# A change to a kernel

A Trainium2 kernel in raw Bass. Each change is traced through the code before it is run; then its result is given, and at the end why.

## The inputs

From the reference program:

~~~python
kernel_name = 'mk_seq_postln_d2_jaxref_r4_2f2ebc'
~~~

The reference program's inputs, by name, type and shape:

~~~text
L0_attn_x: float32 [8, 512, 256]
L0_attn_past_kv: float32 [16, 16, 16]
L0_attn_W_qkv: float32 [256, 768]
L0_attn_gn_weight: float32 [16]
L0_attn_gn_bias: float32 [16]
L0_ffn_W_fc: float32 [1024, 256]
L0_ffn_ln_w: float32 [1024]
L0_ffn_ln_b: float32 [1024]
L0_ffn_W_proj: float32 [256, 1024]
L1_attn_Wq: float32 [256, 256]
L1_attn_Wk: float32 [256, 256]
L1_attn_Wv: float32 [256, 256]
L1_attn_lambda_params: float32 [4]
L1_attn_g1: float32 [256]
L1_attn_g2: float32 [16]
L1_attn_g3: float32 [256]
L1_attn_W1: float32 [256, 256]
L1_attn_W2: float32 [256, 256]
L1_ffn_w_router: float32 [256, 8]
L1_ffn_wi: float32 [8, 256, 1024]
L1_ffn_wo: float32 [8, 1024, 256]
~~~

## The kernel

This version passes the check below. Parts that the changes do not touch are left out, as marked.

~~~python
from contextlib import ExitStack
import numpy as np
import concourse.bass as bass
from concourse import mybir
F32 = mybir.dt.float32
F32R = mybir.dt.float32r
BF16 = mybir.dt.bfloat16
I32 = mybir.dt.int32
U32 = mybir.dt.uint32
ALU = mybir.AluOpType
ACT = mybir.ActivationFunctionType
AX = mybir.AxisListType
P = 128
BATCH, SEQ, DIM = 8, 512, 256
TOKENS = BATCH * SEQ
TILES = TOKENS // P
TPB = SEQ // P
KD = DIM // P
HEADS, HD = 16, 16
HPK = P // HD
HID = 1024
NH = HID // P
LN_EPS = 1e-5
# ... lines 24 to 33 left out
EXPERTS, CAP, TOPK, MGROUPS = 8, 160, 2, 2
TPG = TILES // MGROUPS
ROWS = MGROUPS * CAP
SLOTS = EXPERTS * ROWS
# ... lines 38 to 71 left out
class Signal:
    def __init__(self, net, ctx, name, head=0):
        self.sem = ctx.enter_context(net.nc.semaphore(name))
        self.head = head
        net.signals.append(self.sem)
        if head:
            net.nc.sync.sem_inc(self.sem, head)
    def after(self, count):
        return count + self.head
class Steps:
    def __init__(self, sem):
        self.sem, self.base, self.k = sem, 0, 0
    def done(self, more=0):
        self.k += more
        return self.base + self.k
    def enter(self, i, per):
        self.entry, self.per = self.base + self.k, per
        self.base, self.k = self.entry + i * per, 0
    def leave(self, times):
        assert self.k == self.per, (self.k, self.per)
        self.base, self.k = self.entry + times * self.per, 0
class Net:
    def __init__(self, nc, ctx, args):
        self.nc, self.args, self.ctx = nc, args, ctx
        self.sb = lambda name, shape, dt=F32: ctx.enter_context(nc.sbuf_tensor(name, shape, dt))
        self.passed = ctx.enter_context(nc.semaphore("passed"))
        self.passed_act = ctx.enter_context(nc.semaphore("passed_act"))
        self.passed_pool = ctx.enter_context(nc.semaphore("passed_pool"))
# ... lines 100 to 104 left out
        self.ye_dram = nc.dram_tensor("ye_dram", [SLOTS + 1, DIM], F32).ap()
# ... lines 106 to 108 left out
        self.idx_back = self.sb("idx_back", [P, TILES, TOPK], U32)
# ... lines 110 to 124 left out
def retention(net, ctx):
    nc, a = net.nc, net.args
    def sb(name, shape, dt=F32):
        return ctx.enter_context(nc.sbuf_tensor("r_" + name, shape, dt))
    def ps(name, shape):
        return ctx.enter_context(nc.psum_tensor("r_" + name, shape, F32))
    def sig(name, head=0):
        return Signal(net, ctx, "r_" + name, head)
# ... lines 133 to 138 left out
    two = range(2)
# ... lines 140 to 168 left out
    w_in = sig("w_in")
    x_in = [sig(f"x_in{i}") for i in range(4)]
# ... lines 171 to 208 left out
        for dst, src in ((gnw, "L0_attn_gn_weight"), (gnb, "L0_attn_gn_bias")):
# ... lines 210 to 238 left out
        steps = Steps(pool_step.sem)
# ... lines 240 to 321 left out
    def _(pe):
# ... lines 323 to 391 left out
        def mix_of(b, t, r):
            i = b * TPB + t
            pe.wait_ge(s_taken.sem, s_taken.after(4 * i + r + 1))
            for g in range(4):
                half, rows = g // 2, slice(32 * r, 32 * r + 32)
                cols = slice(half * P + 32 * r, half * P + 32 * r + 32)
# ... lines 398 to 401 left out
        def update(b, t):
            i = b * TPB + t
            if t < TPB - 1:
# ... lines 405 to 407 left out
                for half in range(KD):
                    cols = slice(half * P, (half + 1) * P)
# ... lines 410 to 457 left out
    def _(dve):
        steps = Steps(dve_step.sem)
# ... lines 460 to 528 left out
        def add_rows(b, t):
            i = b * TPB + t
            dve.wait_ge(back_made.sem, back_made.after(i + 1))
            dve.wait_ge(x_kept.sem, x_kept.after(i + 1))
            dve.tensor_tensor(y1[t][:, :], pB[t % 2], flat(i), ALU.add).then_inc(back_taken.sem, 1)
            dve.wait_ge(back_taken.sem, back_taken.after(i + 1))
            dve.bn_stats(bst[:, t, :], y1[t][:, :]).then_inc(steps.sem, 1)
            dve.wait_ge(steps.sem, steps.done(1))
            dve.sem_inc(net.passed, 1)
            dve.bn_aggr(mv[:, t, :], bst[:, t, :]).then_inc(mv_ready.sem, 1)
        def norm_rows(b, t):
            i = b * TPB + t
            dve.wait_ge(rstd_ready.sem, rstd_ready.after(i + 1))
            dve.tensor_scalar(flat(i), y1[t][:, :], mv[:, t, 0:1], rstd[:, t:t + 1], ALU.subtract, ALU.mult)
# ... lines 543 to 574 left out
def rstd_of(pool, steps, out, var, eps, net, scale=1.0):
    pool.sem_inc(net.passed_pool, 1)
    pool.tensor_scalar(out, var, scale, eps, ALU.mult, ALU.add).then_inc(steps.sem, 1)
    pool.wait_ge(steps.sem, steps.done(1))
    return pool.tensor_tensor(out, out, net.table["minushalf"][:, 0:out.shape[1]], ALU.pow)
def staggered(eng, count, front, back, steps=None, per=0):
    front(0, 0)
    with eng.Fori(0, count // 2 - 1) as i:
        if steps:
            steps.enter(i, per)
        for p in range(2):
            front(2 * i + p + 1, (p + 1) % 2)
            back(2 * i + p, p)
        if steps:
            steps.leave(count // 2 - 1)
    front(count - 1, 1)
    back(count - 2, 0)
    back(count - 1, 1)
def batches(eng, body, steps=None, per=0):
    body(0, 0, False, True)
    with eng.Fori(0, BATCH // 2 - 1) as i:
        if steps:
            steps.enter(i, 2 * per)
        for p in range(2):
            body(2 * i + 1 + p, 1 - p, True, True)
        if steps:
            steps.leave(BATCH // 2 - 1)
    body(BATCH - 1, 1, True, False)
def tile_of(net, i):
    return net.x_res[:, bass.ds(i, 1), :].rearrange("p a d -> p (a d)")
class Phase:
    def __init__(self, net, ctx, prefix):
        self.net, self.ctx, self.prefix = net, ctx, prefix
    def sb(self, name, shape, dt=F32):
        return self.ctx.enter_context(self.net.nc.sbuf_tensor(f"{self.prefix}_{name}", shape, dt))
    def ps(self, name, shape):
        return self.ctx.enter_context(self.net.nc.psum_tensor(f"{self.prefix}_{name}", shape, F32))
    def sig(self, name, head=0):
        return Signal(self.net, self.ctx, f"{self.prefix}_{name}", head)
def prepare(net, ctx):
    nc, a = net.nc, net.args
    ph = Phase(net, ctx, "w")
# ... lines 617 to 653 left out
    def _(dve):
        steps = Steps(step.sem)
# ... lines 656 to 675 left out
        for n, (_, dst) in enumerate(banks):
            dve.wait_ge(turned.sem, turned.after(n + 1))
            src = pT[n % 2][:, :, :]
            if len(dst.shape) == 3:
                src = src.rearrange("p (k m) n -> p k (m n)", k=KD)
            else:
                src = src.rearrange("p k n -> p (k n)")
# ... lines 683 to 719 left out
def ternary_ffn(net, ctx):
    nc = net.nc
    ph = Phase(net, ctx, "f")
    two, four = range(2), range(4)
# ... lines 724 to 731 left out
    yst, ymv, yrs = ph.sb("yst", [P, TPB, 6]), ph.sb("ymv", [P, TPB, 2]), ph.sb("yrs", [P, TPB])
# ... lines 733 to 740 left out
    rows_ready, yrs_ready, step, pool_step = ph.sig("rows_ready", 1), ph.sig("yrs_ready"), ph.sig("step"), ph.sig("pool_step")
# ... lines 742 to 744 left out
    def _(pool):
        steps = Steps(pool_step.sem)
# ... lines 747 to 758 left out
        def add(b, p, c):
# ... lines 760 to 766 left out
        def body(b, p, before, behind):
            if before:
                base(b - 1)
            for c in range(1, NH):
                if c == 7 and before:
                    outer(b - 1)
                add(b, p, c)
                if c == 1 and before:
                    inner(b - 1)
# ... lines 776 to 780 left out
    def _(act):
# ... lines 782 to 798 left out
        def body(b, p, before, behind):
            for c in range(NH):
                gelu(b, c)
                if c or before:
                    square(b if c else b - 1, (c - 1) % NH)
                if behind:
                    if c == 0:
                        act.sem_inc(net.passed_act, 1)
                        copy(b + 1)
                    if c in (4, 6):
                        take(b + 1, 1 - p, (c - 4) // 2)
# ... lines 810 to 815 left out
    def _(pe):
# ... lines 817 to 833 left out
        def down(b, c):
            n = NH * b + c
            pe.wait_ge(split.sem, split.after(n + 1))
            for t in range(TPB):
                if c == 0:
                    pe.wait_ge(y_taken.sem, y_taken.after(TPB * b + t + 1 - TPB))
                out, cols = pY[:, t, 0:DIM + 2], slice(t * P, (t + 1) * P)
# ... lines 841 to 851 left out
        def body(b, p, before, behind):
            for c in range(NH):
                up(b, p, c)
                if c >= 2:
                    down(b, c - 2)
                elif before:
                    down(b - 1, c + NH - 2)
                    if c == 1:
                        sums(b - 1, 1 - p)
                if behind and c in (3, 5):
                    turn(b + 1, 1 - p, (c - 3) // 2)
# ... lines 863 to 869 left out
    def _(dve):
        steps = Steps(step.sem)
# ... lines 872 to 895 left out
        def rows(b, t):
# ... lines 897 to 899 left out
            dve.scalar_tensor_tensor(out=y[:, t, :], in0=y[:, t, :], scalar=rs[:, t:t + 1], in1=xb[:, t, :],
                                     op0=ALU.mult, op1=ALU.add).then_inc(steps.sem, 1)
            dve.wait_ge(steps.sem, steps.done(1))
            dve.bn_stats(yst[:, t, :], y[:, t, :]).then_inc(steps.sem, 1)
            dve.wait_ge(steps.sem, steps.done(1))
            dve.sem_inc(net.passed, 1)
# ... lines 906 to 908 left out
        def norm(b):
            dve.wait_ge(yrs_ready.sem, yrs_ready.after(b + 1))
            for t in range(TPB):
                dve.tensor_scalar(tile_of(net, b * TPB + t), y[:, t, :], ymv[:, t, 0:1], yrs[:, t:t + 1], ALU.subtract, ALU.mult)\
                    .then_inc(steps.sem, 1)
            dve.wait_ge(steps.sem, steps.done(TPB))
        def body(b, p, before, behind):
            for c in range(NH):
                divide(b, c)
                if before:
                    if c == 1:
                        take(b - 1)
                    if 3 <= c < 7:
                        rows(b - 1, c - 3)
                    if c == 7:
                        norm(b - 1)
                if behind and c in (4, 6):
                    low(b + 1, 1 - p, (c - 4) // 2)
# ... lines 927 to 933 left out
def attention_inputs(net, ctx):
    nc, a = net.nc, net.args
    ph = Phase(net, ctx, "q")
    two = range(2)
# ... lines 938 to 955 left out
    ex_free, stored = ph.sig("ex_free", 2), [ph.sig(f"stored{i}", 16 * 3) for i in two]
# ... lines 957 to 964 left out
    def _(sp):
# ... lines 966 to 968 left out
        def store(b, p):
            sp.wait_ge(third_ready.sem, third_ready.after(ITEMS * b + ITEMS))
            for n in range(3):
                sp.dma_start(net.qkv_dram[n, :, bass.ds(b * TPB, TPB), :, :, :].rearrange("(k p) t g s w -> p k (t g s w)", p=P),
                             res[p][n][:, :, :, :, :, :].rearrange("p k t g s w -> p k (t g s w)"))\
                    .then_inc(stored[p].sem, 16)
        with sp.Fori(0, BATCH // 2) as i:
            for p in two:
                store(2 * i + p, p)
        for p in two:
            sp.wait_ge(stored[p].sem, stored[p].after(48 * BATCH // 2))
    @block.gpsimd
    def _(pool):
        steps = Steps(pool_step.sem)
# ... lines 983 to 995 stand in the diff
        act.wait_ge(lam_ready.sem, lam_ready.after(1))
        nc.scalar.activation(lmb[:, 2:4], lmb[:, 0:2], ACT.Exp).then_inc(exp_lam.sem, 1)
        def front(b, p):
            xn_free = b + 1 - 2
            if not isinstance(b, int) or b >= 2:
                act.wait_ge(turned.sem, turned.after(xn_free))
                act.sem_inc(net.passed_act, 1)
# ... lines 1003 to 1008 stand in the diff
                ins = nc.scalar.activation(xn[p][:, t, :], tile_of(net, b * TPB + t), ACT.Copy, scale=rs[p][:, t:t + 1])
            ins.then_inc(xn_ready.sem, 1)
        def second(b, p, n):
# ... lines 1012 to 1018 stand in the diff
                act.wait_ge(ex_free.sem, ex_free.after(m + 1 - 2))
                nc.scalar.activation(ex[n % 2][:, :], pE[n % 2][:, :], ACT.Exp)
# ... lines 1021 to 1029 stand in the diff
            pe.wait_ge(xn_ready.sem, xn_ready.after(b + 1))
            if not (isinstance(b, int) and b == 0):
                pe.wait_ge(xT_ready.sem, xT_ready.after(b))
            for k in range(KD):
# ... lines 1034 to 1040 stand in the diff
                if n < 4:
                    if not (first and n < 2):
                        pe.wait_ge(e_taken.sem, e_taken.after(4 * b + n - 1))
                    out, made = pE[n % 2], e_made
                else:
                    if not first:
                        pe.wait_ge(v_taken.sem, v_taken.after(2 * b + n - 4 - 1))
                    out, made = pV[n % 2], v_made
# ... lines 1049 to 1055 stand in the diff
        dve.wait_ge(par_in.sem, par_in.after(32))
# ... lines 1057 to 1059 left out
        dve.tensor_tensor(lmb[:, 0:1], lmb[:, 2:3], lmb[:, 3:4], ALU.subtract).then_inc(steps.sem, 1)
        dve.wait_ge(steps.sem, steps.done(1))
        dve.tensor_scalar(lmb[:, 0:1], lmb[:, 0:1], LAMBDA_INIT, 1.0, ALU.add, ALU.add).then_inc(steps.sem, 1)
        dve.wait_ge(steps.sem, steps.done(1))
        dve.tensor_scalar(lmb[:, 1:2], net.table["firsthalf"], lmb[:, 0:1], 1.0, ALU.mult, ALU.add).then_inc(steps.sem, 1)
        dve.wait_ge(steps.sem, steps.done(1))
        dve.tensor_tensor(lmb[:, 1:2], lmb[:, 1:2], lmb[:, 0:1], ALU.subtract).then_inc(steps.sem, 1)
# ... lines 1067 to 1069 left out
        def front(b, p):
            dve.wait_ge(turned.sem, turned.after(b + 1))
            for k in range(KD):
                ins = dve.tensor_scalar(xT[p][:, k, :], pX[k][:, :], g1[:, k:k + 1], None, ALU.mult)
            ins.then_inc(xT_ready.sem, 1)
        def third(b, p, n):
# ... lines 1076 to 1082 stand in the diff
                dst = full[n % 3][:, :, :, :].rearrange("p t g w -> p (t g w)")
                if n < 4:
                    dve.wait_ge(e_taken.sem, e_taken.after(4 * b + n + 1))
                    dve.scalar_tensor_tensor(out=rl[n % 2][:, :], in0=ex[n % 2][:, :], scalar=1.0, in1=rl[n % 2][:, :],
                                             op0=ALU.min, op1=ALU.add).then_inc(steps.sem, 1)
# ... lines 1088 to 1091 left out
                if n < 2:
                    ins = dve.tensor_scalar(dst, rl[n % 2][:, :], 1.0, qscale[:, :], ALU.subtract, ALU.mult)
                elif n < 4:
                    ins = dve.tensor_scalar(dst, rl[n % 2][:, :], 1.0, None, ALU.subtract)
# ... lines 1096 to 1101 left out
                    dve.wait_ge(v_taken.sem, v_taken.after(2 * b + n - 4 + 1))
# ... lines 1103 to 1111 stand in the diff
    two = range(2)
# ... lines 1113 to 1130 left out
        ph.sig(n, 4) for n in ("a_made", "o_made", "first_ready", "rest_ready", "second_ready", "third_ready"))
    o_taken, w_made, w_act, w_dve = (ph.sig(n, 4) for n in ("o_taken", "w_made", "w_act", "w_dve"))
    squared, sums_ready, root_ready, scaled, es_ready, er_ready = (
        ph.sig(n) for n in ("squared", "sums_ready", "root_ready", "scaled", "es_ready", "er_ready"))
# ... lines 1135 to 1139 left out
    def _(sp):
# ... lines 1141 to 1145 left out
        def rows(dst, src, u, s, diagonal, sig):
            for j in range(GROUPS):
                to = dst[j * HD:(j + 1) * HD, j * HD:(j + 1) * HD, :, :] if diagonal else dst[j * HD:(j + 1) * HD, :, :, :]
                sp.dma_start(to.rearrange("p h s w -> p h (s w)"),
                             src[:, :, bass.ds(u * GROUPS + j, 1), s, :, :].rearrange("e h t s w -> e (h t) (s w)")).then_inc(sig.sem, 16)
# ... lines 1151 to 1164 left out
    def _(pool):
        pool.memset(vb[:, :, :, :].rearrange("p a s b -> p (a s b)"), 0.0).then_inc(cleared_v.sem, 1)
        def split(u, c):
# ... lines 1168 to 1170 left out
            pool.tensor_tensor(rest[c % 2][:, :, :], rest[c % 2][:, :, :], at[c % 2][:, 0, :, :], ALU.subtract).then_inc(rest_ready.sem, 1)
            pool.wait_ge(second_ready.sem, second_ready.after(n + 1))
            pool.tensor_tensor(at[c % 2][:, 2, :, :], rest[c % 2][:, :, :], at[c % 2][:, 1, :, :], ALU.subtract).then_inc(third_ready.sem, 1)
# ... lines 1174 to 1277 left out
        steps = Steps(step.sem)
# ... lines 1279 to 1341 left out
def attention_mlp(net, ctx):
    nc, a = net.nc, net.args
    ph = Phase(net, ctx, "m")
    two = range(2)
# ... lines 1346 to 1352 left out
    yst, ymv, yrs = ph.sb("yst", [P, TPB, 6]), ph.sb("ymv", [P, TPB, 2]), ph.sb("yrs", [P, TPB])
# ... lines 1354 to 1357 left out
    w_in, copied, turned, aT_ready = (ph.sig(n) for n in ("w_in", "copied", "turned", "aT_ready"))
    h_made, gelued, y_made, y_taken = ph.sig("h_made"), ph.sig("gelued"), ph.sig("y_made", 2), ph.sig("y_taken", 2)
    s_ready, mv_ready, yrs_ready, xn_ready = (ph.sig(n) for n in ("s_ready", "mv_ready", "yrs_ready", "xn_ready"))
# ... lines 1361 to 1369 left out
    def _(pool):
        steps = Steps(pool_step.sem)
# ... lines 1372 to 1376 left out
        def body(b, p, before, behind):
            if behind:
                base(b + 1, 1 - p)
            pool.wait_ge(mv_ready.sem, mv_ready.after(b + 1))
            rstd_of(pool, steps, yrs[:, :], ymv[:, :, 1], LN_EPS, net).then_inc(yrs_ready.sem, 1)
# ... lines 1382 to 1384 left out
    def _(pe):
# ... lines 1386 to 1425 left out
        def body(b, p, before, behind):
            if before:
                turn_x(b - 1, 0)
            if behind:
                turn(b + 1)
            down(b)
            if before:
                turn_x(b - 1, 1)
            if behind:
                up(b + 1)
            if before:
                logits(b - 1)
# ... lines 1438 to 1444 left out
    def _(act):
        def copy(b):
            act.sem_inc(net.passed_act, 1)
# ... lines 1448 to 1464 left out
        def body(b, p, before, behind):
            if behind:
                copy(b + 1)
            if before:
                take_x(b - 1, 0)
            if behind:
                take(b + 1)
            if before:
                take_x(b - 1, 1)
            if behind:
                gelu(b + 1)
# ... lines 1476 to 1482 left out
    def _(dve):
        steps = Steps(step.sem)
        def rows(b, p):
            dve.wait_ge(s_ready.sem, s_ready.after(b + 1))
            for h in two:
                dve.wait_ge(y_made.sem, y_made.after(2 * b + h + 1))
                dve.tensor_tensor(y[:, 2 * h:2 * h + 2, :], pY[h][:, :, :], s[p][:, 2 * h:2 * h + 2, :], ALU.add).then_inc(y_taken.sem, 1)
            for t in range(TPB):
                if t % 2 == 0:
                    dve.wait_ge(y_taken.sem, y_taken.after(2 * b + t // 2 + 1))
                ins = dve.bn_stats(yst[:, t, :], y[:, t, :])
            ins.then_inc(steps.sem, 1)
            dve.wait_ge(steps.sem, steps.done(1))
            dve.sem_inc(net.passed, 1)
            for t in range(TPB):
                ins = dve.bn_aggr(ymv[:, t, :], yst[:, t, :])
            ins.then_inc(mv_ready.sem, 1)
        def norm(b):
            dve.wait_ge(yrs_ready.sem, yrs_ready.after(b + 1))
            dve.wait_ge(z_turned.sem, z_turned.after(2 * b))
            for t in range(TPB):
                ins = dve.tensor_scalar(xn[:, t, :], y[:, t, :], ymv[:, t, 0:1], yrs[:, t:t + 1], ALU.subtract, ALU.mult)
            ins.then_inc(xn_ready.sem, 1)
            for t in range(TPB):
                ins = dve.tensor_scalar(tile_of(net, b * TPB + t), y[:, t, :], ymv[:, t, 0:1], yrs[:, t:t + 1], ALU.subtract, ALU.mult)
            ins.then_inc(steps.sem, 1)
            dve.wait_ge(steps.sem, steps.done(1))
        def keep_logits(b):
            dve.wait_ge(l_made.sem, l_made.after(b + 1))
            dve.tensor_copy(net.lg[:, bass.ds(b * TPB, TPB), :], pL[:, :, :]).then_inc(l_taken.sem, 1)
        def body(b, p, before, behind):
            rows(b, p)
            norm(b)
            if before:
                keep_logits(b - 1)
        batches(dve, body, steps, 2)
        keep_logits(BATCH - 1)
# ... lines 1520 to 1525 stand in the diff
    m1 = ph.sb("m1", [P, TILES])
    big = [P, MGROUPS, TOPK, TPG, EXPERTS]
# ... lines 1528 to 1530 left out
    idx_out = ph.sb("idx_out", big[:-1], U32)
    zeros = ph.sb("zeros", [P, SLOTS // P * DIM])
    pP, pN = ph.ps("pP", [P, 512]), ph.ps("pN", [P, 512])
    shifted, exped, mask_ready, counted, idx_ready, step, cleared = (
        ph.sig(n) for n in ("shifted", "exped", "mask_ready", "counted", "idx_ready", "step", "cleared"))
    zero_ready, sent = ph.sig("zero_ready"), ph.sig("sent")
    def flat(t):
        return t[:, :, :, :, :].rearrange("p g k t e -> p (g k t e)")
    nc.all_engine_barrier()
# ... lines 1540 to 1545 stand in the diff
        sp.wait_ge(cleared.sem, cleared.after(32))
    @block.gpsimd
    def _(pool):
        pool.wait_ge(idx_ready.sem, idx_ready.after(1))
        pool.wait_ge(cleared.sem, cleared.after(32))
        for g in range(MGROUPS):
            for k in range(TOPK):
                for t in range(TPG):
                    pool.indirect_dma_start(net.xe_dram[:, :], bass.IndirectOffsetOnAxis(ap=idx_out[:, g, k, t:t + 1], axis=0),
                                            net.x_res[:, g * TPG + t, :], None, bounds_check=SLOTS - 1, oob_is_err=False)\
                        .then_inc(sent.sem, 16)
        pool.wait_ge(sent.sem, sent.after(16 * MGROUPS * TOPK * TPG))
# ... lines 1558 to 1567 left out
    def _(dve):
        dve.memset(zeros[:, :], 0.0).then_inc(zero_ready.sem, 1)
        steps = Steps(step.sem)
        def each(x):
            return x[:, :].rearrange("p (t a) -> p t a", a=1).broadcast_to([P, TILES, EXPERTS])
        dve.tensor_reduce(m1[:, :], lg[:, :, :], AX.X, ALU.max).then_inc(steps.sem, 1)
        dve.wait_ge(steps.sem, steps.done(1))
        dve.tensor_tensor(lg[:, :, :], lg[:, :, :], each(m1), ALU.subtract).then_inc(shifted.sem, 1)
        dve.wait_ge(exped.sem, exped.after(1))
        dve.tensor_reduce(m1[:, :], pr[:, :, :], AX.X, ALU.add).then_inc(steps.sem, 1)
# ... lines 1578 to 1582 left out
        first = net.table["first"].rearrange("p (a e) -> p a e", a=1).broadcast_to([P, TILES, EXPERTS])
        mview = mask[:, :, :, :, :]
        for k in range(TOPK):
            gate = net.gates[:, k, :]
            dve.tensor_reduce(gate, pr[:, :, :], AX.X, ALU.max).then_inc(steps.sem, 1)
            dve.wait_ge(steps.sem, steps.done(1))
            dve.tensor_tensor(s8[:, :, :], pr[:, :, :], gate.rearrange("p (t a) -> p t a", a=1).broadcast_to([P, TILES, EXPERTS]), ALU.is_equal).then_inc(steps.sem, 1)
# ... lines 1590 to 1598 left out
            dve.scalar_tensor_tensor(out=pr[:, :, :], in0=tmp[:, :, :], scalar=-2.0, in1=pr[:, :, :], op0=ALU.mult, op1=ALU.add).then_inc(steps.sem, 1)
            dve.wait_ge(steps.sem, steps.done(1))
        dve.sem_inc(mask_ready.sem, 1)
# ... lines 1602 to 1606 left out
        src, dist = 0, 1
        av = [t[:, :, :, :, :].rearrange("p g k t e -> p g (k t) e") for t in acc]
        while dist < TOPK * TPG:
            dve.tensor_copy(av[1 - src][:, :, 0:dist, :], av[src][:, :, 0:dist, :]).then_inc(steps.sem, 1)
            dve.wait_ge(steps.sem, steps.done(1))
            dve.tensor_tensor(av[1 - src][:, :, dist:, :], av[src][:, :, dist:, :], av[src][:, :, 0:TOPK * TPG - dist, :], ALU.add).then_inc(steps.sem, 1)
            dve.wait_ge(steps.sem, steps.done(1))
            src, dist = 1 - src, 2 * dist
        dve.tensor_tensor(flat(acc[src]), flat(acc[src]), flat(tot), ALU.subtract).then_inc(steps.sem, 1)
        dve.wait_ge(steps.sem, steps.done(1))
        dve.tensor_tensor(flat(pos), pP[:, :], flat(acc[src]), ALU.add).then_inc(steps.sem, 1)
# ... lines 1618 to 1624 left out
        dve.tensor_reduce(f4(posk), f5(pos), AX.X, ALU.add).then_inc(steps.sem, 1)
        dve.wait_ge(steps.sem, steps.done(1))
        base = net.table["base"].rearrange("p (a e) -> p a e", a=1).broadcast_to([P, MGROUPS * TOPK * TPG, EXPERTS])
        dve.tensor_tensor(f5(pos), f5(mask), base, ALU.mult).then_inc(steps.sem, 1)
        dve.wait_ge(steps.sem, steps.done(1))
        dve.tensor_reduce(f4(row), f5(pos), AX.X, ALU.add).then_inc(steps.sem, 1)
        dve.wait_ge(steps.sem, steps.done(1))
        for g in range(MGROUPS):
            r = row[:, g, :, :].rearrange("p k t -> p (k t)")
            dve.scalar_tensor_tensor(out=r, in0=r, scalar=float(g * CAP - 1), in1=posk[:, g, :, :].rearrange("p k t -> p (k t)"),
                               op0=ALU.add, op1=ALU.add).then_inc(steps.sem, 1)
# ... lines 1636 to 1638 left out
        dve.tensor_scalar(f4(idxf), f4(row), float(SLOTS), None, ALU.subtract).then_inc(steps.sem, 1)
# ... lines 1640 to 1642 left out
        dve.tensor_scalar(f4(idxf), f4(idxf), float(SLOTS), None, ALU.add).then_inc(steps.sem, 1)
        dve.wait_ge(steps.sem, steps.done(1))
        dve.tensor_copy(idx_out[:, :, :, :].rearrange("p g k t -> p (g k t)"), f4(idxf)).then_inc(steps.sem, 1)
        dve.wait_ge(steps.sem, steps.done(1))
# ... lines 1647 to 1658 stand in the diff
    yo = [ph.sb(f"yo{i}", [P, 3, DIM]) for i in two]
# ... lines 1660 to 1670 stand in the diff
    def _(sp):
        def front(e, p):
            if later(e, 2):
# ... lines 1674 to 1681 stand in the diff
                    sp.wait_ge(d_act.sem, d_act.after(2 * e + 1))
                elif r == 1:
                    sp.wait_ge(d_dve.sem, d_dve.after(e + 1))
                else:
                    sp.wait_ge(d_act.sem, d_act.after(2 * e + 2))
                sp.dma_start(net.ye_dram[bass.ds(e * ROWS + r0, n), :], yo[p][0:n, r, :]).then_inc(stored[p].sem, 16)
        staggered(sp, EXPERTS, front, back)
        for p in two:
            sp.wait_ge(stored[p].sem, stored[p].after(48 * EXPERTS // 2))
    @block.tensor
    def _(pe):
        def front(e, p):
            pe.wait_ge(x_in[p].sem, x_in[p].after(48 * (e // 2 + 1) if isinstance(e, int) else 24 * (e - p) + 48))
            if later(e, 1):
                pe.wait_ge(xT_ready.sem, xT_ready.after(e))
            for k in range(KD):
# ... lines 1698 to 1704 stand in the diff
                if later(e, 1) or c >= 4:
                    pe.wait_ge((h_act, h_dve)[c % 2].sem, (h_act, h_dve)[c % 2].after(4 * e + c // 2 - 1))
# ... lines 1707 to 1712 stand in the diff
                if r == 2:
                    pe.wait_ge(d_act.sem, d_act.after(2 * e + 1))
                elif later(e, 1):
                    pe.wait_ge((d_act if r == 0 else d_dve).sem, (d_act if r == 0 else d_dve).after(2 * e if r == 0 else e))
# ... lines 1717 to 1723 stand in the diff
            for c in range(0, NH, 2):
                act.wait_ge(h_made.sem, h_made.after(NH * e + c + 1))
                nc.scalar.activation(hT[p][:, c, :], pH[c % 4][:, :], ACT.Relu).then_inc(h_act.sem, 1)
            act.wait_ge(stored[p].sem, stored[p].after(48 * (e // 2) if isinstance(e, int) else 24 * (e - p)))
            for r in (0, 2):
                n = RTILES[r][1]
                act.wait_ge(d_made.sem, d_made.after(3 * e + r + 1))
                nc.scalar.activation(yo[p][0:n, r, :], pD[0][0:n, :], ACT.Copy).then_inc(d_act.sem, 1)
        staggered(act, EXPERTS, lambda e, p: None, back)
    @block.vector
    def _(dve):
        def front(e, p):
            dve.wait_ge(turned.sem, turned.after(e + 1))
# ... lines 1737 to 1750 stand in the diff
    NB = 4
    idx = [ph.sb(f"idx{i}", [P, TOPK], U32) for i in range(NB)]
    ya = [[ph.sb(f"ya{k}{i}", [P, DIM]) for k in range(TOPK)] for i in range(NB)]
    y, yo = ([ph.sb(f"{n}{i}", [P, DIM]) for i in range(NB)] for n in ("y", "yo"))
    yst, ymv, yrs = ([ph.sb(f"{n}{i}", [P, w]) for i in range(NB)] for n, w in (("yst", 6), ("ymv", 2), ("yrs", 1)))
    gathered = [ph.sig(f"gathered{i}") for i in range(NB)]
    stored = [ph.sig(f"stored{i}", 16) for i in range(NB)]
    ya_used, ymv_ready, yrs_ready, normed, step, pool_step, ones_ready = (
        ph.sig(n, h) for n, h in (("ya_used", NB), ("ymv_ready", 0), ("yrs_ready", 0), ("normed", NB), ("step", 0),
# ... lines 1760 to 1762 left out
    block = ctx.enter_context(nc.Block())
    @block.gpsimd
    def _(pool):
        steps = Steps(pool_step.sem)
        with pool.Fori(0, TILES // NB) as b:
            steps.enter(b, NB * 2)
            for t in range(NB):
                i = b * NB + t
                pool.wait_ge(ya_used.sem, ya_used.after(i + 1 - NB))
                cols = net.idx_back[:, bass.ds(i, 1), :].rearrange("p a k -> p (a k)")
                pool.tensor_copy(idx[t][:, :], cols).then_inc(steps.sem, 1)
                pool.wait_ge(steps.sem, steps.done(1))
                pool.sem_inc(net.passed_pool, 1)
                for k in range(TOPK):
                    pool.indirect_dma_start(ya[t][k][:, :], None, net.ye_dram[:, :],
                                            bass.IndirectOffsetOnAxis(ap=idx[t][:, k:k + 1], axis=0),
                                            bounds_check=SLOTS, oob_is_err=False).then_inc(gathered[t].sem, 16)
            for t in range(NB):
                i = b * NB + t
                pool.wait_ge(ymv_ready.sem, ymv_ready.after(i + 1))
                rstd_of(pool, steps, yrs[t][:, :], ymv[t][:, 1:2], LN_EPS, net).then_inc(yrs_ready.sem, 1)
            steps.leave(TILES // NB)
    @block.vector
    def _(dve):
        steps = Steps(step.sem)
        with dve.Fori(0, TILES // NB) as b:
            steps.enter(b, 3 * NB)
            for t in range(NB):
                i = b * NB + t
                dve.wait_ge(gathered[t].sem, gathered[t].after(32 * (b + 1)))
                dve.wait_ge(normed.sem, normed.after(i + 1 - NB))
                src = tile_of(net, i)
                for k in range(TOPK):
                    gate = net.gates[:, k, bass.ds(i, 1)]
                    ins = dve.scalar_tensor_tensor(out=y[t][:, :], in0=ya[t][k][:, :], scalar=gate, in1=src, op0=ALU.mult, op1=ALU.add)
                    ins.then_inc(steps.sem, 1)
                    dve.wait_ge(steps.sem, steps.done(1))
                    src = y[t][:, :]
                dve.sem_inc(ya_used.sem, 1)
                dve.bn_stats(yst[t][:, :], y[t][:, :]).then_inc(steps.sem, 1)
                dve.wait_ge(steps.sem, steps.done(1))
                dve.sem_inc(net.passed, 1)
                dve.bn_aggr(ymv[t][:, :], yst[t][:, :]).then_inc(ymv_ready.sem, 1)
            for t in range(NB):
                i = b * NB + t
                dve.wait_ge(yrs_ready.sem, yrs_ready.after(i + 1))
                dve.wait_ge(stored[t].sem, stored[t].after(16 * b))
                dve.tensor_scalar(yo[t][:, :], y[t][:, :], ymv[t][:, 0:1], yrs[t][:, :], ALU.subtract, ALU.mult)\
                    .then_inc(normed.sem, 1)
            steps.leave(TILES // NB)
    @block.sync
    def _(sp):
        with sp.Fori(0, TILES // NB) as b:
            for t in range(NB):
                i = b * NB + t
                sp.wait_ge(normed.sem, normed.after(i + 1))
                sp.dma_start(out_rows[bass.ds(i, 1), :, :].rearrange("a p d -> (a p) d"), yo[t][:, :]).then_inc(stored[t].sem, 16)
        for s in stored:
            sp.wait_ge(s.sem, s.after(16 * TILES // NB))
PHASES = [prepare, retention, ternary_ffn, attention_inputs, per_token_attention, attention_mlp, route, experts, combine]
FINAL = True
def program(nc, args, out, phases=len(PHASES), shown=False):
    with ExitStack() as whole:
        net = Net(nc, whole, args)
        net.out = out
        for phase in PHASES[:phases]:
            net.signals = []
# ... lines 1830 to 1835 left out
            for sem in net.signals:
# ... lines 1837 to 1839 left out
        if shown:
            with ExitStack() as ctx:
                done = ctx.enter_context(nc.semaphore("shown"))
                block = ctx.enter_context(nc.Block())
                src = net.att_res if shown == "att" else net.x_res
                @block.sync
                def _(sp):
                    sp.dma_start(out.rearrange("b (t p) d -> p (b t) d", p=P), src[:, :, :]).then_inc(done, 16)
                    sp.wait_ge(done, 16)
NAMES = ["L0_attn_x", "L0_attn_past_kv", "L0_attn_W_qkv", "L0_attn_gn_weight", "L0_attn_gn_bias", "L0_ffn_W_fc",
         "L0_ffn_ln_w", "L0_ffn_ln_b", "L0_ffn_W_proj", "L1_attn_Wq", "L1_attn_Wk", "L1_attn_Wv",
         "L1_attn_lambda_params", "L1_attn_g1", "L1_attn_g2", "L1_attn_g3", "L1_attn_W1", "L1_attn_W2",
         "L1_ffn_w_router", "L1_ffn_wi", "L1_ffn_wo"]
def kernel(**inputs):
# ... lines 1854 to 1858 left out
    args = {n: nc.dram_tensor(n, a.shape, mybir.dt.from_np(a.dtype), kind="ExternalInput").ap() for n, a in arrays.items()}
# ... lines 1860 to 1862 left out
~~~

## The check

Each version is built for the chip and then run in the instruction-level simulator with its race detector on. The run must end, and the outputs must be finite and agree with the reference within bounds. A version can fail by a data race, a semaphore race, a deadlock, NaN or inf, wrong values, a read of memory that it has not written, or a refusal by the build. The simulator fills memory that was never written with NaN and refuses most reads of bytes that still belong to an earlier tile. The race detector takes semaphore waits and drains, with what follows from them, as order. Queue order serves between TensorE's matmuls and transposes, except in the row-tile case below; on another engine it does not order a compute instruction's write after an earlier compute instruction's read, whatever the distance. It also counts as data races, when nothing orders them, two engines on one PSUM bank and 32-partition quadrant, reads included; two matmuls from different row tiles of one tiling mode into one bank and quadrant; and two Pool instructions in which different Q7 cores both read or both write the same 16 partitions, the cores being counted from each operand's start partition. A wait on an engine's compute instruction covers its earlier compute instructions. Most reads of SBUF or PSUM bytes last written under another tensor's name are refused, padding included.

## Change 1, to the kernel above

~~~diff
--- before.py
+++ after.py
@@ -983,13 +983,16 @@
         def front(b, p):
             pool.wait_ge(ssq_ready.sem, ssq_ready.after(b + 1))
             rstd_of(pool, steps, rs[p][:, :], ssq[p][:, :], RMS_EPS, net, 1.0 / DIM).then_inc(rs_ready.sem, 1)
-        def back(b, p):
+        def body(b, p, before, behind):
+            if behind:
+                front(b + 1, 1 - p)
             for n in range(ITEMS):
                 m = ITEMS * b + n
                 pool.wait_ge(full_ready.sem, full_ready.after(m + 1))
                 pool.wait_ge(third_ready.sem, third_ready.after(m + 1 - 3))
                 pool.tensor_tensor(rest[n % 3][:, :, :, :], full[n % 3][:, :, :, :], part(p, n, 0), ALU.subtract).then_inc(rest_ready.sem, 1)
-        staggered(pool, BATCH, front, back, steps, 2)
+        front(0, 0)
+        batches(pool, body, steps, 1)
     @block.scalar
     def _(act):
         act.wait_ge(par_in.sem, par_in.after(32))
@@ -1003,6 +1006,7 @@
             for t in range(TPB):
                 ins = nc.scalar.activation(sqv[:, t, :], tile_of(net, b * TPB + t), ACT.Square, accum_out=ssq[p][:, t:t + 1])
             ins.then_inc(ssq_ready.sem, 1)
+        def norm(b, p):
             act.wait_ge(rs_ready.sem, rs_ready.after(b + 1))
             act.sem_inc(net.passed_act, 1)
             for t in range(TPB):
@@ -1012,7 +1016,9 @@
             m = ITEMS * b + n
             act.wait_ge(rest_ready.sem, rest_ready.after(m + 1))
             nc.scalar.activation(part(p, n, 1), rest[n % 3][:, :, :, :], ACT.Copy).then_inc(second_ready.sem, 1)
-        def back(b, p):
+        def body(b, p, before, behind):
+            if behind:
+                front(b + 1, 1 - p)
             for n in range(4):
                 m = 4 * b + n
                 act.wait_ge(e_made.sem, e_made.after(m + 1))
@@ -1021,9 +1027,13 @@
                 nc.scalar.activation(rl[n % 2][:, :], pE[n % 2][:, :], ACT.Relu).then_inc(e_taken.sem, 1)
                 if n >= 2:
                     second(b, p, n - 2)
+            if behind:
+                norm(b + 1, 1 - p)
             for n in range(2, ITEMS):
                 second(b, p, n)
-        staggered(act, BATCH, front, back)
+        front(0, 0)
+        norm(0, 0)
+        batches(act, body)
     @block.tensor
     def _(pe):
         def front(b, p):
@@ -1034,7 +1044,7 @@
                 for t in range(TPB):
                     mm = pe.transpose(pX[k][:, t * P:(t + 1) * P], xn[p][:, t, k * P:(k + 1) * P], net.table["ident"])
             mm.then_inc(turned.sem, 1)
-        def back(b, p):
+        def body(b, p, before, behind):
             first = isinstance(b, int) and b == 0
             pe.wait_ge(xT_ready.sem, xT_ready.after(b + 1))
             for n in range(6):
@@ -1049,7 +1059,10 @@
                 for k in range(KD):
                     mm = pe.matmul(out[:, :], net.wqkvT[:, k, n * P:(n + 1) * P], xT[p][:, k, :], start=(k == 0), stop=(k == KD - 1))
                 mm.then_inc(made.sem, 1)
-        staggered(pe, BATCH, front, back)
+            if behind:
+                front(b + 1, 1 - p)
+        front(0, 0)
+        batches(pe, body)
     @block.vector
     def _(dve):
         steps = Steps(step.sem)
@@ -1076,7 +1089,7 @@
             m = ITEMS * b + n
             dve.wait_ge(second_ready.sem, second_ready.after(m + 1))
             dve.tensor_tensor(part(p, n, 2), rest[n % 3][:, :, :, :], part(p, n, 1), ALU.subtract).then_inc(third_ready.sem, 1)
-        def back(b, p):
+        def body(b, p, before, behind):
             dve.wait_ge(stored[p].sem, stored[p].after(48 * (b // 2) if isinstance(b, int) else 24 * (b - p)))
             for n in range(ITEMS):
                 m = ITEMS * b + n
@@ -1103,9 +1116,12 @@
                 dve.tensor_copy(part(p, n, 0), full[n % 3][:, :, :, :]).then_inc(full_ready.sem, 1)
                 if n >= 2:
                     third(b, p, n - 2)
+            if behind:
+                front(b + 1, 1 - p)
             third(b, p, ITEMS - 2)
             third(b, p, ITEMS - 1)
-        staggered(dve, BATCH, front, back, steps, 2 * 4)
+        front(0, 0)
+        batches(dve, body, steps, 4)
 def per_token_attention(net, ctx):
     nc, a = net.nc, net.args
     ph = Phase(net, ctx, "t")
@@ -1520,6 +1536,11 @@
 def route(net, ctx):
     nc, a = net.nc, net.args
     ph = Phase(net, ctx, "g")
+    net.wi = [net.sb(f"wi{i}", [P, KD, HID]) for i in range(2)]
+    net.wo = [net.sb(f"wo{i}", [P, NH, DIM]) for i in range(2)]
+    own, net.signals = net.signals, []
+    net.w_in = [Signal(net, net.ctx, f"w_in{i}") for i in range(2)]
+    net.signals = own
     two = range(2)
     lg = net.lg
     pr, s8, tmp = ph.sb("pr", [P, TILES, EXPERTS]), ph.sb("s8", [P, TILES, EXPERTS]), ph.sb("tmp", [P, TILES, EXPERTS])
@@ -1540,6 +1561,8 @@
     block = ctx.enter_context(nc.Block())
     @block.sync
     def _(sp):
+        for e in range(2):
+            load_expert(net, sp, e, e)
         sp.wait_ge(zero_ready.sem, zero_ready.after(1))
         sp.dma_start(net.xe_dram.rearrange("(p r) d -> p (r d)", p=P), zeros[:, :]).then_inc(cleared.sem, 16)
         sp.dma_start(net.ye_dram[SLOTS:SLOTS + 1, :], zeros[0:1, 0:DIM]).then_inc(cleared.sem, 16)
@@ -1647,12 +1670,15 @@
         dve.tensor_copy(net.idx_back[:, :, :].rearrange("p (g t) k -> p g k t", g=MGROUPS), idxf[:, :, :, :]).then_inc(steps.sem, 1)
         dve.wait_ge(steps.sem, steps.done(1))
         dve.sem_inc(idx_ready.sem, 1)
+def load_expert(net, sp, e, p):
+    a = net.args
+    sp.dma_start(net.wi[p][:, :, :], a["L1_ffn_wi"][bass.ds(e, 1), :, :].rearrange("a (k p) n -> p (a k) n", p=P)).then_inc(net.w_in[p].sem, 16)
+    sp.dma_start(net.wo[p][:, :, :], a["L1_ffn_wo"][bass.ds(e, 1), :, :].rearrange("a (k p) n -> p (a k) n", p=P)).then_inc(net.w_in[p].sem, 16)
 def experts(net, ctx):
     nc, a = net.nc, net.args
     ph = Phase(net, ctx, "e")
     two = range(2)
-    wi = [ph.sb(f"wi{i}", [P, KD, HID]) for i in two]
-    wo = [ph.sb(f"wo{i}", [P, NH, DIM]) for i in two]
+    wi, wo, w_in = net.wi, net.wo, net.w_in
     xr = [ph.sb(f"xr{i}", [P, 3, DIM]) for i in two]
     xT = [ph.sb(f"xT{i}", [P, KD, ROWS]) for i in two]
     hT = [ph.sb(f"hT{i}", [P, NH, ROWS]) for i in two]
@@ -1660,11 +1686,17 @@
     pX = [ph.ps(f"pX{k}", [P, ROWS]) for k in range(KD)]
     pH = [ph.ps(f"pH{i}", [P, ROWS]) for i in range(4)]
     pD = [ph.ps(f"pD{i}", [P, DIM]) for i in two]
-    w_in, x_in, stored = ([ph.sig(f"{n}{i}", h) for i in two] for n, h in (("w_in", 0), ("x_in", 0), ("stored", 48)))
+    x_in, stored = ([ph.sig(f"{n}{i}", h) for i in two] for n, h in (("x_in", 0), ("stored", 48)))
     turned, xT_ready, h_made, h_act, h_dve, d_made, d_act, d_dve = (
         ph.sig(n, 1) for n in ("turned", "xT_ready", "h_made", "h_act", "h_dve", "d_made", "d_act", "d_dve"))
     def later(i, n):
         return not isinstance(i, int) or i >= n
+    def in_pairs(eng, body):
+        with eng.Fori(0, EXPERTS // 2 - 1) as i:
+            for p in two:
+                body(2 * i + p, p, True)
+        body(EXPERTS - 2, 0, True)
+        body(EXPERTS - 1, 1, False)
     nc.all_engine_barrier()
     block = ctx.enter_context(nc.Block())
     @block.sync
@@ -1674,8 +1706,8 @@
                 sp.wait_ge(d_made.sem, d_made.after(3 * (e - 1)))
             for r, (r0, n) in enumerate(RTILES):
                 sp.dma_start(xr[p][0:n, r, :], net.xe_dram[bass.ds(e * ROWS + r0, n), :]).then_inc(x_in[p].sem, 16)
-            sp.dma_start(wi[p][:, :, :], a["L1_ffn_wi"][bass.ds(e, 1), :, :].rearrange("a (k p) n -> p (a k) n", p=P)).then_inc(w_in[p].sem, 16)
-            sp.dma_start(wo[p][:, :, :], a["L1_ffn_wo"][bass.ds(e, 1), :, :].rearrange("a (k p) n -> p (a k) n", p=P)).then_inc(w_in[p].sem, 16)
+            if later(e, 2):
+                load_expert(net, sp, e, p)
         def back(e, p):
             for r, (r0, n) in enumerate(RTILES):
                 if r == 0:
@@ -1698,7 +1730,7 @@
                 for r, (r0, n) in enumerate(RTILES):
                     mm = pe.transpose(pX[k][:, r0:r0 + n], xr[p][0:n, r, k * P:(k + 1) * P], net.table["ident"][0:n, 0:n])
             mm.then_inc(turned.sem, 1)
-        def back(e, p):
+        def body(e, p, behind):
             pe.wait_ge(w_in[p].sem, w_in[p].after(32 * (e // 2 + 1) if isinstance(e, int) else 16 * (e - p) + 32))
             pe.wait_ge(xT_ready.sem, xT_ready.after(e + 1))
             for c in range(NH):
@@ -1707,6 +1739,8 @@
                 for k in range(KD):
                     mm = pe.matmul(pH[c % 4][:, :], wi[p][:, k, c * P:(c + 1) * P], xT[p][:, k, :], start=(k == 0), stop=(k == KD - 1))
                 mm.then_inc(h_made.sem, 1)
+            if behind:
+                front(e + 1, 1 - p)
             pe.wait_ge(h_act.sem, h_act.after(4 * e + 4))
             pe.wait_ge(h_dve.sem, h_dve.after(4 * e + 4))
             for r, (r0, n) in enumerate(RTILES):
@@ -1717,7 +1751,8 @@
                 for c in range(NH):
                     mm = pe.matmul(pD[r % 2][0:n, :], hT[p][:, c, r0:r0 + n], wo[p][:, c, :], start=(c == 0), stop=(c == NH - 1))
                 mm.then_inc(d_made.sem, 1)
-        staggered(pe, EXPERTS, front, back)
+        front(0, 0)
+        in_pairs(pe, body)
     @block.scalar
     def _(act):
         def back(e, p):
@@ -1737,14 +1772,17 @@
             for k in range(KD):
                 ins = dve.tensor_copy(xT[p][:, k, :], pX[k][:, :])
             ins.then_inc(xT_ready.sem, 1)
-        def back(e, p):
+        def body(e, p, behind):
             for c in range(1, NH, 2):
                 dve.wait_ge(h_made.sem, h_made.after(NH * e + c + 1))
                 dve.tensor_scalar(hT[p][:, c, :], pH[c % 4][:, :], 0.0, None, ALU.max).then_inc(h_dve.sem, 1)
+            if behind:
+                front(e + 1, 1 - p)
             dve.wait_ge(stored[p].sem, stored[p].after(48 * (e // 2) if isinstance(e, int) else 24 * (e - p)))
             dve.wait_ge(d_made.sem, d_made.after(3 * e + 2))
             dve.tensor_copy(yo[p][:, 1, :], pD[1][:, :]).then_inc(d_dve.sem, 1)
-        staggered(dve, EXPERTS, front, back)
+        front(0, 0)
+        in_pairs(dve, body)
 def combine(net, ctx):
     nc = net.nc
     ph = Phase(net, ctx, "c")
~~~

### Trace

1. Hunks in order.
   - attention_inputs Pool: `staggered` becomes `body` under `batches`, per 1 (`rs`, `ssq`, `rest`).
   - ACT: `front` is split into `front` and `norm` (`sqv`, `ssq`, `xn`, `rs_ready`, `turned`).
   - PE: `front(b + 1)` follows the six projections (`pX`, `xT`, `pE`, `pV`).
   - DVE: `front(b + 1)` comes before the last two `third` calls, per 4.
   - route: allocates `net.wi`, `net.wo` and `net.w_in`, and SP loads experts 0 and 1.
   - `load_expert` is added.
   - experts: uses the net-wide names, adds `in_pairs`, and SP loads under `later(e, 2)`. PE and DVE place `front(e + 1)` mid-body.

2. Do the step counts in attention_inputs hold? Pool's `front` has one `steps.done(1)`. `front(0,0)` and body 0 give 2. The loop enters with 2*1 and calls `front` twice per trip, so `assert self.k == self.per` sees 2. Three trips give 6, and body 7 skips it: 8 in all. DVE has four printed steps per body (n<4) and enters with 2*4, the same as the former 2 * 4 per trip. Lines 1096 to 1101 are left out, but they are unchanged. The counts match.

3. Can ACT overwrite something still in use? Order: front(0), norm(0), front(1), four e items, norm(1), six seconds, front(2).
   - `sqv` at front(2): norm(1) waited on `rs_ready` 2, which follows Pool's wait on `ssq_ready` 2, so the earlier Square writes are covered.
   - `ssq[0]` at front(2): Pool read it before `rs_ready` 1, which ACT has awaited.
   - `xn[0]` at norm(2): front(2) waited `turned.after(1)`, the transposes of batch 0.
   - `rs[0]` rewritten by Pool for batch 2: it waits `ssq_ready` 3, a later ACT instruction than norm(0).
   
   All four are ordered by waits.

4. Is there a cycle among the four engines? Take b=3. ACT front(4) waits `turned` for batch 2, made at the end of PE body 1. Pool front(4) needs ACT front(4), which precedes ACT's e items. ACT norm(4) needs only that Pool front. PE front(4) needs `xn_ready` 5 from norm(4) and `xT_ready` 4 from DVE front(3). DVE front(4) needs `turned` 5, after PE body 3, whose e and v banks DVE and ACT have already drained. DVE's third(2) at n=4 needs ACT second(2), after norm(4), which waits on nothing from DVE. At the end, body 7 skips every front. No cycle closes.

5. `xT[p]` at DVE front(b+1): the previous reader is PE body(b-1). `turned.after(b + 2)` comes from a PE instruction after body(b), so that read is covered. `pX` is rewritten by PE front(b+1) after `xT_ready.after(b + 1)`, so the DVE reads are covered too.

6. route memory. `wi` costs 2*1024*4 = 8 KiB and `wo` 8*256*4 = 8 KiB, two of each: 32 KiB, the same as experts already held. route's own big item is `zeros`, 20*256*4 = 20 KiB. The new tensors are entered before any route tensor, so the longer lifetime does not cross the stack. The loads are issued after `nc.all_engine_barrier()`. `net.w_in` is kept out of `net.signals`, so the per-phase handling of `net.signals` does not see it. Route leaves `w_in[0]` and `w_in[1]` heading for 32 each, and SP waits on `zero_ready` and `cleared`, never on `w_in`.

7. Does experts skip the loads for both e=0 and e=1? The guard is `if later(e, 2): load_expert(...)`, with `return not isinstance(i, int) or i >= n`. SP still uses `staggered`. `front(0, 0)` has the int 0, so it is skipped. Expert 1 is reached by `front(2 * i + p + 1, (p + 1) % 2)` inside `eng.Fori(0, 3)`. There i is a loop value, so e is not an int and `later` returns True for every trip, trip 0 included. At i=0, p=0 the machine has e=1 and p=1, and it waits `d_made.after(3 * 0)`, met by the head of 1. It then issues `load_expert(net, sp, 1, 1)` again.

8. route's DMAs write `wi[1]` and `wo[1]`, and nothing printed on SP waits on their own `w_in`. The reload writes the same bytes immediately after the x loads. The Trainium skill (DMA page) states that two DMAs on one queue are not ordered and that only the full completion semaphore orders them. That is a write beside a write. What the left-out lines 1830 to 1839 do at phase end is not shown; even if they finish route's loads, a second conflict stands.

9. The second conflict is the PE read. `body(1, 1, True)` in trip 0 waits `w_in[1].after(16 * (1 - 1) + 32)` = 32, which route's two increments already give. The reload adds 32 more, and nothing makes PE await 64 before `pe.matmul(..., wi[1] ...)` for expert 1. The x loads' semaphore does not cover the later weight DMAs. So the reload's writes to `wi[1]` are unordered with the matmul reads.

10. Counts afterwards: e=3 waits 16*2+32 = 64, met by the reload rather than by expert 3's load. The load for e=3 is issued after `d_made` 6, and PE body 3 can run on old or half-written weights. Expert 5 waits 96 and expert 7 waits 128, each one load early. Slot 0 is right: route 32, then e=2, 4, 6 give 64, 96, 128.

11. Remaining places in experts. PE front(e+1) in the loop has x_in 24*((e+1)-(1-p))+48: e=0 gives 48, e=1 gives 96, and int 7 gives 192. These match three DMAs of 16 per slot. DVE front(e+1) writes `xT[1-p]` after `turned`, which comes after up(e-1) on PE. `hT[p]` is rewritten only after `h_made` for e, later than down(e-2). SP front(e+1) waits `d_made` for e-1, and PE front(e+1) sits before down(e), so no cycle forms. The h and d waits in trip 0 fall to after(-1) or after(0), met by the heads of 1.

12. Weighing. The attention_inputs reordering holds. The double load of expert 1 happens on every schedule, because `later` cannot be False inside the loop. Its effect is DMA writes to `wi[1]` unordered with PE's reads for expert 1. Wrong weights for experts 3, 5 and 7 come after. The forecast is a failure by data race.

Verdict before the run: it fails with a data race (chance of passing: 3 in 100).

### Result

The version failed with a data race.

~~~text
RaceCondition: Single-core race (core 0)
READ(wi1) without proper synchronization with prior op WRITE(wi1) that updates w_in1 to 48, but this READ only waited on w_in1 >= 32. The prior op is SDMA packets on HWDGE queue of SP (qSPDynamicHW) engines 0,1,2,3,4,5,6,7,8,9,10,11,12,13,14,15 (#294 on engine 0).
Prior Instruction I-10251 :  SP DMACopy out=[dt.float32@wi1_set:[[2048, 128], [1024, 2], [1, 1024]], R64[SP_bcreg0_lo:SP_bcreg0_hi]] in=[dt.float32@L1_ffn_wi_set:R[SP_tmp_10249][[1024, 128], [131072, 2], [1, 1024]], R64[SP_bcreg0_lo:SP_bcreg0_hi]] queue=qSPDynamicHW mode=Copy oob_is_err=True cce_op=AluOpType.bypass single_packet=False ant_dge_precooked=True  update:S[w_in1]+=16
Current Instruction I-10467 :  PE Matmult wait:S[e_h_act]>=R[PE_tmp_10464] out=[dt.float32@e_pH0_set:[[320, 128], [1, 320]]] in=[dt.float32@e_xT1_set:[[640, 128], [1, 320]], dt.float32@wi1_set:[[2048, 128], [1, 128]]] start_tensor_calc=True stop_tensor_calc=False tile_size=(128, 128) tile_position=(0, 0) 
~~~

## Trying a fix

Steps 7 and 9 found it: I-10251 is SP's reload of `wi1`, raising `w_in1` to 48, while I-10467 on PE waited only for 32. A repair must make expert 1's `front` see a plain integer; peeling it on SP keeps both preloads.

~~~diff
--- before.py
+++ after.py
@@ -1718,5 +1718,12 @@
                     sp.wait_ge(d_act.sem, d_act.after(2 * e + 2))
                 sp.dma_start(net.ye_dram[bass.ds(e * ROWS + r0, n), :], yo[p][0:n, r, :]).then_inc(stored[p].sem, 16)
-        staggered(sp, EXPERTS, front, back)
+        front(0, 0)
+        front(1, 1)
+        back(0, 0)
+        with sp.Fori(0, EXPERTS // 2 - 1) as i:
+            for p in two:
+                front(2 * i + 2 + p, p)
+                back(2 * i + 1 + p, 1 - p)
+        back(EXPERTS - 1, 1)
         for p in two:
             sp.wait_ge(stored[p].sem, stored[p].after(48 * EXPERTS // 2))
~~~

SP keeps its order, but `front(1, 1)` now skips the reload. The loop covers fronts 2 to 7 and backs 1 to 6, and `back(7, 1)` ends it. Each slot of `w_in` then reads 32, 64, 96 and 128 for its own experts, and every later load waits on `d_made` of the expert two before. The remaining risk is a second fault behind the first in the reordered PE and DVE bodies; their printed counts hold, so a pass is likely. Chance of passing: 88 in 100.

The patched version passed the check.

The pass bears out the double load as the cause. The run was in the simulator, not on a chip, and tested the order at phase end only with the rest. The patch cures the fault, keeps SP's order and gives up neither preload nor overlap. The cause's "must make expert 1's `front` see a plain integer" is too strong: preloading only expert 0, with a matching guard, would also end the double load, at the price of expert 1's preload.

## Why change 1 failed

The deciding rule comes from the Trainium skill's DMA page: only the full completion count shows that data has landed, so before a read the waits must cover every load that could still be writing its slot. Before the change SP's `front` was the only loader. It loaded each expert once, and each load added the 32 that PE's next wait on that slot expected.

A chip would be exposed too. Expert 1's reload rewrites the same bytes, but it lifts `w_in1` to 64, which is all expert 3 awaits. Expert 3's matmuls may read `wi1` before its own load lands; 5 and 7 are likewise one load short (not run).

The trace in hindsight. Steps 7 and 9 decided it, and step 10's counts 64, 96 and 128 recount correctly.

Step 3, "norm(1), six seconds", is false: two `second` calls run inside the e items, and only `range(2, ITEMS)` follows `norm`. The conclusion is unharmed.

Step 11, "fall to after(-1) or after(0)", is false: at e=0, c=4 asks `h_act.after(1)`, c=6 asks after(2), and r=2 asks `d_act.after(1)`. Those waits are met by the instructions they count, so the verdict is unharmed.

Step 8 put route's write beside the reload; the message names the reload's write against PE's read. The run did not report that write pair.

The early waits for experts 3, 5 and 7 are absent from the patched version.

To carry over. When a load moves to an earlier phase and a guard that treats every loop value as true is meant to skip it, run the loop's first trip for each skipped index. Then compare the semaphore's total per slot with every consumer wait.
